# A change to a kernel

A Trainium2 kernel in raw Bass. Each change is traced through the code before it is run; then its result is given, and at the end why.

## The inputs

From the reference program:

~~~python
kernel_name = 'mk_perceiver_d1_seqx_r2_2ac3cc'
~~~

The reference program's inputs, by name, type and shape:

~~~text
x: float32 [8, 64, 512]
ctx_1024: float32 [8, 512, 512]
L0_xattn_Wq: float32 [512, 512]
L0_xattn_bq: float32 [512]
L0_xattn_Wk: float32 [512, 512]
L0_xattn_bk: float32 [512]
L0_xattn_Wv: float32 [512, 512]
L0_xattn_bv: float32 [512]
L0_xattn_Wo: float32 [512, 512]
L0_xattn_bo: float32 [512]
L0_attn_w_qkv: float32 [512, 1536]
L0_attn_proj_matrix: float32 [16, 32, 128]
L0_attn_w_out: float32 [512, 512]
L0_attn_b_out: float32 [512]
L0_ffn_gate_w: float32 [16, 512]
L0_ffn_Wg: float32 [16, 1024, 512]
L0_ffn_Wu: float32 [16, 1024, 512]
L0_ffn_Wd: float32 [16, 512, 1024]
L0_ffn_Ws_g: float32 [1024, 512]
L0_ffn_Ws_u: float32 [1024, 512]
L0_ffn_Ws_d: float32 [512, 1024]
~~~

## The kernel

This version passes the check below. Parts that the changes do not touch are left out, as marked.

~~~python
from contextlib import ExitStack
import numpy as np
import concourse.bass as bass
from concourse import mybir
F32 = mybir.dt.float32
F32R = mybir.dt.float32r
U32 = mybir.dt.uint32
ALU = mybir.AluOpType
ACT = mybir.ActivationFunctionType
AX = mybir.AxisListType
P = 128
B, L, S, D = 8, 64, 512, 512
H, HD, FEAT = 16, 32, 128
E, CAP, FF = 16, 8, 1024
TOK = B * L
NT = TOK // P
KT = D // P
NS = S // P
NF = FF // P
HPT = P // HD
PAIRS = H // 2
SLOTS = B * CAP
KVW = 48
LGW = 96
EPS = 1e-5
BANK = 512
def perceiver_block(nc, x_d, ctx_d, wq_d, bq_d, wk_d, bk_d, wv_d, bv_d, wo_d, bo_d, wqkv_d, proj_d,
                    wout_d, bout_d, gate_d, wg_d, wu_d, wd_d, wsg_d, wsu_d, wsd_d, out_d):
    main = ExitStack()
    with main:
        def sb(stack, name, shape, dt=F32):
            return stack.enter_context(nc.sbuf_tensor(name, shape, dt))
        def sem(name):
            return main.enter_context(nc.semaphore(name))
# ... lines 35 to 38 left out
        xn_T = sb(main, "xn_T", [P, KT, TOK])
# ... lines 40 to 123 left out
        def qkv_cols(part):
            if part < 4:
                return slice(0, KT), slice(D + P * part, D + P * (part + 1))
            if part < 8:
                return slice(part - 4, part - 3), slice(2 * D, 3 * D)
            return slice(0, KT), slice(P * (part - 8), P * (part - 7))
        moe = ExitStack()
        ws_g = sb(moe, "ws_g", [P, KT, FF])
# ... lines 132 to 134 left out
        ws_d = sb(moe, "ws_d", [P, NF, D])
# ... lines 136 to 147 left out
        hid = sb(moe, "hid", [P, 2, BANK])
# ... lines 149 to 158 left out
        hid_T = sb(moe, "hid_T", [P, 2, KT, P])
# ... lines 160 to 168 left out
        w_g, w_u, w_d = (w_g0, w_g1), (w_u0, w_u1), (w_d0, w_d1)
        score_T = give[:].rearrange("p b l -> p (b l)")[0:E]
        moe.close()
        ps = main.enter_context(nc.psum_tensor("ps", [P, 8, BANK], F32))
        def bank(n):
            return ps[:, n, :]
# ... lines 175 to 179 left out
        wg_in, wu_in, wd_in = ([sem(f"{n}_in{i}") for i in range(2)] for n in ("wg", "wu", "wd"))
        wsg_in, wsu_in, wsd_in = sem("wsg_in"), sem("wsu_in"), sem("wsd_in")
# ... lines 182 to 211 left out
        g_ps, u_ps, gelu_done, hid_done = sem("g_ps"), sem("u_ps"), sem("gelu_done"), sem("hid_done")
        hidT_ps, hidT_done, down_ps, half_done, eo_done = (
            sem("hidT_ps"), sem("hidT_done"), sem("down_ps"), sem("half_done"), sem("eo_done"))
        eo_sent = [sem(f"eo_sent{i}") for i in range(2)]
        sx_done = sem("sx_done")
        y_ps, y_done, out_sent = sem("y_ps"), sem("y_done"), sem("out_sent")
        PROJ, TRANS, AV = (0, 1), ((2, 3), (5, 6)), 4
        SCORE = (5, 6, 7, 2, 5, 6, 7, 3)
        GROUP = PAIRS // 2
        FIRST_K = 4
        EARLY_V = 2
        LN_BANK, RES_BANK = (2, 4, 0), (0, 4)
        ATT_BANK = (0, 1, 2, 7)
        LIN_ORDER = [("p", 8, 0), ("k", 0, 0), ("k", 0, 1), ("p", 9, 0), ("k", 0, 2), ("k", 0, 3), ("p", 10, 0), ("p", 11, 0)]
# ... lines 226 to 230 left out
        def act_relus(u):
            return u % 2 == 0 or u >= NT * KT
        for t in range(NT):
            LIN_ORDER += [("q", 2 + t // 2, 2 * t % 4), ("q", 2 + t // 2, 2 * t % 4 + 1), ("att", 0, t)]
        LIN_ORDER += [("att", 1, t) for t in range(NT)]
        QKV_BY = [("dve",)] * 4 + [("act", "dve")] * 4 + [("dve",)] * 4
        QUARTER = FF // 4
        SHARED = [("s", t, q * QUARTER, QUARTER) for t in range(NT) for q in range(4)]
        ITEMS, REST = SHARED[:2], SHARED[2:]
        for e in range(E):
            ITEMS.append(("e", e))
            for _ in range(2 if e == E - 3 else 1 if 0 < e < E - 3 else 0):
                ITEMS.append(REST.pop(0))
        AT = {item: n for n, item in enumerate(ITEMS)}
        LAST = len(ITEMS) - 1
        Y_BANK = [n for n in range(8) if n not in (2 * (LAST % 2), 2 * (LAST % 2) + 1, 4 + LAST % 2, 6 + LAST % 2)]
        def eo_rows(e):
            halves = slice(0, SLOTS), slice(SLOTS, P)
            return halves[e % 2], halves[1 - e % 2]
        def width(n):
            return ITEMS[n][3] if ITEMS[n][0] == "s" else BANK
        def shared_before(n):
            return sum(item[0] == "s" for item in ITEMS[:n])
        def qkv_bank(n):
            return n % 4 if n < 8 else n - 4
        def qkv_count(n, who):
            return sum(who in by for by in QKV_BY[:n + 1])
        block = main.enter_context(nc.Block())
        @block.sync
        def _(sp):
# ... lines 261 to 282 left out
            sp.wait_ge(qkv_lo_pool, 2 * KT)
            sp.dma_start(ws_g[:], wsg_d).then_inc(wsg_in, 16)
            sp.wait_ge(kv_ps, NT * KT)
            sp.dma_start(ws_u[:], wsu_d).then_inc(wsu_in, 16)
            sp.dma_start(w_u0[:], wu_d[0]).then_inc(wu_in[0], 16)
            sp.dma_start(w_d0[:], wd_d[0]).then_inc(wd_in[0], 16)
            sp.dma_start(ws_d[:], wsd_d).then_inc(wsd_in, 16)
            sp.wait_ge(att_done, 2 * NT)
            sp.dma_start(w_g0[:], wg_d[0]).then_inc(wg_in[0], 16)
            def expert_load(kind, e):
                tiles, src, arrived, used = {"g": (w_g, wg_d, wg_in, g_ps), "u": (w_u, wu_d, wu_in, u_ps),
                                             "d": (w_d, wd_d, wd_in, down_ps)}[kind]
                if e >= 2:
                    sp.wait_ge(used, AT["e", e - 2] + 1)
                sp.dma_start(tiles[e % 2][:], src[e]).then_inc(arrived[e % 2], 16)
            for kind in "gud":
                expert_load(kind, 1)
# ... lines 300 to 307 left out
        def _(pool):
# ... lines 309 to 311 left out
            pool.iota(iota_p[:], [[0, 1]], base=0, channel_multiplier=1,
                      allow_small_or_imprecise_dtypes=True).then_inc(consts, 1)
            pool.wait_ge(consts, 4)
            for hh in range(HPT):
# ... lines 316 to 319 left out
            def add_row_bias(i, row_bias):
                pool.wait_ge(xn_done, NT * (i + 1))
                for t in range(NT):
                    pool.tensor_tensor(x[:, t, :], x[:, t, :], row_bias[:], ALU.add).then_inc(xbias_done, 1)
            for dt in range(KT):
                pool.wait_ge(w_hi, KT + dt + 1)
# ... lines 326 to 338 left out
            for part in range(4, 12):
                tiles, cols = qkv_cols(part)
                pool.wait_ge(qkv_hi_done, part + 1)
                pool.tensor_tensor(wqkv_lo[:, tiles, cols], w_qkv[:, tiles, cols],
                                   wqkv_hi[:, tiles, cols].bitcast(F32), ALU.subtract).then_inc(qkv_lo_pool, 1)
            pool.wait_ge(rows_in, 32)
            add_row_bias(1, bout_rows)
# ... lines 346 to 351 left out
        def _(act):
            def ln_std(k, tiles=range(NT)):
                for t in tiles:
                    act.wait_ge(stats_done, NT * k + t + 1)
                    act.activation(std[:, t:t + 1], var_eps[:, t:t + 1], ACT.Sqrt).then_inc(std_done, 1)
            def ln_copy(k):
                for dt in (0, 2):
                    act.wait_ge(xnT_ps, KT * k + dt + 1)
                    act.copy(xn_T[:, dt, :], bank(LN_BANK[k] + dt)).then_inc(xnT_act, 1)
            def xn_high(k):
                for dt in range(KT):
                    act.wait_ge(xnT_ps, KT * k + dt + 1)
                    act.copy(xn_hi[:, dt, :], bank(LN_BANK[k] + dt)).then_inc(xn_hi_done, 1)
            def ctx_high(b, par):
                act.wait_ge(ctx_in, b * 16)
                act.copy(ctx_hi[:, par], ctx_raw[:]).then_inc(ctx_hi_done, 1)
            def first_high():
                for dt in range(KT):
                    act.wait_ge(wk_in[dt], 16)
                    act.copy(wk_hi[:, dt], wk_raw[:, dt]).then_inc(w_hi, 1)
                    act.wait_ge(ctx0_in[dt], 16)
                    act.copy(ctx_hi[:, 0, dt], ctx_raw[:, dt]).then_inc(ctx_hi_done, 1)
            def v_out(b, st):
                act.wait_ge(v_ps, b * NS + st + 1)
                act.copy(v_s[:, st, :], bank(PROJ[st % 2])).then_inc(v_done, 1)
            def k_out(b, ht, first=False):
                act.wait_ge(k_ps, b * KT + ht + 1)
                act.activation(k_T[:, ht, :], bank(FIRST_K + ht if first else PROJ[ht % 2]), ACT.Identity,
                               bias=bias_k[:, ht:ht + 1], scale=1.0).then_inc(k_done, 1)
            def q_out(ht):
                act.wait_ge(q_ps, ht + 1)
                act.activation(q_T[:, ht, :], bank(2 + ht), ACT.Identity,
                               bias=bias_q_scaled[:, ht:ht + 1], scale=HD ** -0.5).then_inc(q_done, 1)
            def probs_T_out(b, tiles=range(KT)):
                for ht in tiles:
                    act.wait_ge(pT_ps, b * PAIRS + 2 * ht + 1)
                    act.copy(probs_T[:, ht % 2, 0].rearrange("p s c -> p (s c)"), bank(TRANS[ht % 2][0])).then_inc(pT_done[0], 1)
            def values_and_exponents(b, early=0):
                for g in range(2):
                    for i in range(GROUP):
                        p = GROUP * g + i
                        act.wait_ge(max_done, b * PAIRS + p + 1)
                        act.activation(probs[:, p, :], bank(SCORE[p]), ACT.Exp, bias=neg_max[:, p:p + 1], scale=1.0,
                                       accum_out=row_sum[:, p:p + 1]).then_inc(exp_done, 1)
                        if i >= 2 and 2 * g + i - 2 + early < NS:
                            v_out(b, 2 * g + i - 2 + early)
# ... lines 398 to 401 left out
            for dt in range(KT):
                act.copy(wv_hi[:, dt], wv_raw[:, dt]).then_inc(w_hi, 1)
            k_out(0, 0, first=True)
            k_out(0, 1, first=True)
# ... lines 406 to 408 left out
            for dt in range(KT):
                act.copy(wq_hi[:, dt], wq_raw[:, dt]).then_inc(w_hi, 1)
            act.wait_ge(wv_split, KT)
            v_out(0, 0)
# ... lines 413 to 421 left out
            values_and_exponents(0, EARLY_V)
            def step(b, par, more=True):
                if more:
                    ctx_high(b + 1, 1 - par)
                k_out(b, 0)
                k_out(b, 1)
                k_out(b, 2)
                probs_T_out(b - 1, (0, 1))
                k_out(b, 3)
                probs_T_out(b - 1, (2, 3))
                values_and_exponents(b)
# ... lines 433 to 437 left out
            def qkv_high(parts):
                for part in parts:
                    tiles, cols = qkv_cols(part)
                    act.copy(wqkv_hi[:, tiles, cols], w_qkv[:, tiles, cols]).then_inc(qkv_hi_done, 1)
            def heads_high(n, halves, ht):
                act.wait_ge(qkv_ps, n + 1)
                for pr in range(2):
                    rows = slice(64 * pr, 64 * (pr + 1))
                    act.copy(halves[rows, ht, pr, :], ps[rows, qkv_bank(n), :]).then_inc(high_done, 1)
            ln_std(1)
            act.wait_ge(x_done, NT)
# ... lines 449 to 480 left out
            for dt in (0, 2):
                act.wait_ge(attT_ps, dt + 1)
                act.copy(att_T[:, dt, :], bank(ATT_BANK[dt])).then_inc(attT_act, 1)
            ln_std(2)
            ln_copy(2)
            act.wait_ge(lsub_done, 1)
            act.activation(logit[:], logit[:], ACT.Exp).then_inc(lexp_done, 1)
            def item_gelu(n):
                act.wait_ge(g_ps, n + 1)
                w = width(n)
                act.activation(hid[:, n % 2, 0:w], ps[:, 2 * (n % 2), 0:w], ACT.Gelu).then_inc(gelu_done, 1)
            def send(n):
                if ITEMS[n][0] == "s":
                    return
                e = ITEMS[n][1]
                act.wait_ge(eo_done, e + 1)
                for b in range(B):
                    act.dma_start(eo_slot[CAP * e:CAP * (e + 1), b, :],
                                  eo[SLOTS * (e % 2) + CAP * b:SLOTS * (e % 2) + CAP * (b + 1), :]).then_inc(eo_sent[e % 2], 16)
            def item_out(n):
                act.wait_ge(hidT_ps, n + 1)
                w = width(n)
                act.copy(hid_T[:, n % 2].rearrange("p j c -> p (j c)")[:, 0:w], ps[:, 4 + n % 2, 0:w]).then_inc(hidT_done, 1)
                if 0 < n < LAST:
                    send(n - 1)
                if n == LAST:
                    act.wait_ge(down_ps, n + 1)
                    act.copy(hid[0:64, n % 2, :], ps[0:64, 6 + n % 2, :]).then_inc(last_done[0], 1)
                elif ITEMS[n][0] == "e":
                    e = ITEMS[n][1]
                    act.wait_ge(down_ps, n + 1)
                    if e >= 2:
                        act.wait_ge(eo_sent[e % 2], 16 * B * (e // 2))
                    mine, other = eo_rows(e)
                    act.copy(eo[mine, :], ps[other, 6 + n % 2, :]).then_inc(half_done, 1)
            item_gelu(0)
            item_gelu(1)
            for g in range(2 * KT):
                half = slice(32 * (g % 2), 32 * (g % 2 + 1))
                act.wait_ge(slot_ps, g + 1)
                act.copy(x_slot[:, g // 2, :, half].rearrange("p e (t s) -> p t e s", t=2),
                         bank(5 + 2 * (g % 2)).rearrange("p (t e s) -> p t e s", t=2, e=E)).then_inc(slot_done, 1)
            item_out(0)
            for n in range(2, LAST):
                item_gelu(n)
                item_out(n - 1)
            item_out(LAST - 1)
# ... lines 528 to 531 left out
        def _(dve):
            links = [0]
            def link(ins):
                links[0] += 1
                ins.then_inc(chain, 1)
                dve.wait_ge(chain, links[0])
            def ln_stats(t):
                link(dve.bn_stats(stats[:, t, :], x[:, t, :]))
                link(dve.bn_aggr(mean_var[:, t, :], stats[:, t, :]))
                dve.tensor_scalar(var_eps[:, t:t + 1], mean_var[:, t, 1:2], EPS, None, ALU.add).then_inc(stats_done, 1)
            def ln_rows(k, t, xn):
                r, v, w = rstd[:, t:t + 1], var_eps[:, t:t + 1], newton[:, t:t + 1]
                dve.wait_ge(std_done, NT * k + t + 1)
                link(dve.reciprocal(r, std[:, t:t + 1]))
                link(dve.scalar_tensor_tensor(out=w, in0=r, scalar=r, in1=v, op0=ALU.mult, op1=ALU.mult))
                link(dve.tensor_scalar(w, w, -0.5, 1.5, ALU.mult, ALU.add))
                link(dve.tensor_tensor(r, r, w, ALU.mult))
                dve.tensor_scalar(xn[:, t, :], x[:, t, :], mean_var[:, t, 0:1], r,
                                  ALU.subtract, ALU.mult).then_inc(xn_done, 1)
            def residual_ln(k, xn):
                for t in range(NT):
                    dve.wait_ge(xbias_done, NT * (k - 1) + t + 1)
                    dve.wait_ge(res_ps, NT * (k - 1) + t + 1)
                    dve.tensor_tensor(x[:, t, :], bank(RES_BANK[k - 1] + t), x[:, t, :], ALU.add).then_inc(x_done, 1)
                    dve.wait_ge(x_done, NT * (k - 1) + t + 1)
                    ln_stats(t)
                    ln_rows(k, t, xn)
            def ln_copy(k):
                for dt in (1, 3):
                    dve.wait_ge(xnT_ps, KT * k + dt + 1)
                    dve.tensor_copy(xn_T[:, dt, :], bank(LN_BANK[k] + dt)).then_inc(xnT_dve, 1)
            def xn_low(k, lo):
                for dt in range(KT):
                    dve.wait_ge(xn_hi_done, KT * k + dt + 1)
                    dve.tensor_tensor(lo[:, dt, :], bank(LN_BANK[k] + dt), xn_hi[:, dt, :].bitcast(F32),
                                      ALU.subtract).then_inc(xn_split, 1)
            def ctx_low(b, par):
                dve.wait_ge(ctx_hi_done, b + KT)
                dve.tensor_tensor(ctx_lo[:, par], ctx_raw[:], ctx_hi[:, par].bitcast(F32),
                                  ALU.subtract).then_inc(ctx_split, 1)
            def w_low(n, lo, raw, hi):
                dve.wait_ge(w_hi, n)
                dve.tensor_tensor(lo, raw, hi.bitcast(F32), ALU.subtract).then_inc(w_split, 1)
            def first_low():
                for dt in range(KT):
                    w_low(dt + 1, wk_lo[:, dt], wk_raw[:, dt], wk_hi[:, dt])
                    dve.wait_ge(ctx_hi_done, dt + 1)
                    dve.tensor_tensor(ctx_lo[:, 0, dt], ctx_raw[:, dt], ctx_hi[:, 0, dt].bitcast(F32),
                                      ALU.subtract).then_inc(ctx_split, 1)
            def q_out(ht):
                dve.wait_ge(q_ps, ht + 1)
                dve.tensor_scalar(q_T[:, ht, :], bank(2 + ht), bias_q[:, ht:ht + 1], HD ** -0.5,
                                  ALU.add, ALU.mult).then_inc(q_done, 1)
            def probs_T_out(b, tiles=range(KT)):
                for ht in tiles:
                    dve.wait_ge(pT_ps, b * PAIRS + 2 * ht + 2)
                    dve.tensor_copy(probs_T[:, ht % 2, 1].rearrange("p s c -> p (s c)"), bank(TRANS[ht % 2][1])).then_inc(pT_done[1], 1)
            def o_out(b):
                dve.wait_ge(o_ps, b * KT + KT)
                dve.tensor_tensor(o_T[:, :, bass.ds(b * L, L)],
                                  bank(AV)[:, 0:KT * L].rearrange("p (t l) -> p t l", l=L),
                                  bias_v[:].unsqueeze(2).to_broadcast([P, KT, L]), ALU.add).then_inc(o_done, 1)
            def normalise(b, p):
                dve.wait_ge(exp_done, b * PAIRS + p + 1)
                dve.reciprocal(row_inv[:, p:p + 1], row_sum[:, p:p + 1]).then_inc(inv_done, 1)
                dve.wait_ge(inv_done, b * PAIRS + p + 1)
                dve.tensor_scalar(probs[:, p, :], probs[:, p, :], row_inv[:, p:p + 1], None,
                                  ALU.mult).then_inc(prob_done, 1)
            def softmax(b):
                for g in range(2):
                    dve.wait_ge(score_ps, 2 * b + g + 1)
                    for i in range(GROUP):
                        p = GROUP * g + i
                        dve.tensor_reduce(neg_max[:, p:p + 1], bank(SCORE[p]), AX.X, ALU.max,
                                          negate=True).then_inc(max_done, 1)
                    for i in range(GROUP):
                        normalise(b, GROUP * g + i)
# ... lines 609 to 625 left out
            def step(b, par, more=True):
                if more:
                    ctx_low(b + 1, 1 - par)
                probs_T_out(b - 1)
                o_out(b - 1)
                softmax(b)
# ... lines 632 to 638 left out
            def qkv_low(part):
                tiles, cols = qkv_cols(part)
                dve.wait_ge(qkv_hi_done, part + 1)
                dve.tensor_tensor(wqkv_lo[:, tiles, cols], w_qkv[:, tiles, cols],
                                  wqkv_hi[:, tiles, cols].bitcast(F32), ALU.subtract).then_inc(qkv_lo_dve, 1)
            highs = [0]
            def heads_low(n, halves, ht):
                for pr in range(2):
                    rows, to = slice(64 * pr, 64 * (pr + 1)), slice(64 * (1 - pr), 64 * (2 - pr))
                    highs[0] += 1
                    dve.wait_ge(high_done, highs[0])
                    ins = dve.tensor_tensor(halves[to, ht, pr, :], ps[rows, qkv_bank(n), :],
                                            halves[rows, ht, pr, :].bitcast(F32), ALU.subtract)
                ins.then_inc(qkv_dve, 1)
# ... lines 653 to 669 left out
            for kind, i, r in LIN_ORDER:
                if kind in "kq":
# ... lines 672 to 675 left out
                    if act_relus(u):
                        dve.wait_ge(frelu_done, sum(act_relus(v) for v in range(u + 1)))
                        dve.scalar_tensor_tensor(out=dst, in0=exps[:, u % 3, :], scalar=1.0,
                                                 in1=relus[:, u % 3, :], op0=ALU.min,
                                                 op1=ALU.add).then_inc(feat_done, 1)
                    else:
                        link(dve.tensor_scalar(exps[:, u % 3, :], exps[:, u % 3, :], 1.0, None, ALU.min))
                        dve.scalar_tensor_tensor(out=dst, in0=bank(u % 3), scalar=0.0, in1=exps[:, u % 3, :],
                                                 op0=ALU.max, op1=ALU.add).then_inc(feat_done, 1)
                    u += 1
                elif kind == "p":
# ... lines 687 to 716 left out
            def over_experts(v):
                return v[:].unsqueeze(2).to_broadcast([P, NT, E])
            def item_hidden(n):
                dve.wait_ge(gelu_done, n + 1)
                dve.wait_ge(u_ps, n + 1)
                w = width(n)
                dve.tensor_tensor(hid[:, n % 2, 0:w], hid[:, n % 2, 0:w], ps[:, 2 * (n % 2) + 1, 0:w],
                                  ALU.mult).then_inc(hid_done, 1)
            def item_sum(n):
                kind, i = ITEMS[n][:2]
                if kind == "s":
                    if shared_before(n):
                        dve.wait_ge(sx_done, shared_before(n))
                    dve.wait_ge(down_ps, n + 1)
                    dve.tensor_tensor(x[:, i, :], bank(6 + n % 2), x[:, i, :], ALU.add).then_inc(sx_done, 1)
                elif n == LAST:
                    dve.wait_ge(down_ps, n + 1)
                    dve.tensor_copy(hid[64:P, n % 2, :], ps[64:P, 6 + n % 2, :]).then_inc(last_done[1], 1)
                else:
                    dve.wait_ge(half_done, i + 1)
                    mine, _ = eo_rows(i)
                    dve.tensor_tensor(eo[mine, :], ps[mine, 6 + n % 2, :], eo[mine, :], ALU.add).then_inc(eo_done, 1)
            dve.wait_ge(logit_ps, 1)
            got = ps[:, 6, 0:NT * LGW].rearrange("p (t c) -> p t c", t=NT)[:, :, 0:E]
# ... lines 741 to 758 left out
            own = ident[0:E, 0:E].unsqueeze(2).to_broadcast([E, E, SLOTS])
            def spread(src, dst):
                flat = src[:].rearrange("e b c -> e (b c)").unsqueeze(1).to_broadcast([E, E, SLOTS])
                dve.tensor_tensor(dst[0:E], flat, own, ALU.mult).then_inc(spread_done, 1)
            spread(top_f, spread_i)
            pick2 = pick[:].rearrange("p e s -> p (e s)")
# ... lines 765 to 767 left out
                dve.tensor_scalar(pick2[:, cols], bank(4 + i), iota_p[:, 0:1], None, ALU.is_equal).then_inc(pick_done, 1)
            spread(top_w, spread_w)
            item_hidden(0)
            item_hidden(1)
            dve.wait_ge(pick_done, 2)
            for i in range(2):
                dve.wait_ge(pick_ps, i + 3)
# ... lines 775 to 785 left out
            for i in range(2):
                dve.wait_ge(give_ps, i + 1)
                for par in range(2):
                    src = bank(5 + 2 * i).rearrange("p (b u l) -> p b u l", u=2, l=L).rearrange(
                        "p (t v) u l -> p t v u l", v=2)[:, :, par, par, :]
                    dst = give[:, 4 * i:4 * (i + 1), :].rearrange("p (t v) l -> p t v l", v=2)[:, :, par, :]
                    dve.tensor_copy(dst, src).then_inc(give_done, 1)
            dve.wait_ge(give_ps, 3)
            dve.tensor_copy(give_last[:].rearrange("p t c -> p (t c)"), bank(4)).then_inc(give_done, 1)
            for n in range(2, LAST):
                item_hidden(n)
                item_sum(n - 1)
            item_sum(LAST - 1)
            item_hidden(LAST)
            item_sum(LAST)
            dve.wait_ge(sx_done, len(SHARED))
            for t in range(NT):
                dve.wait_ge(y_ps, t + 1)
                dve.tensor_tensor(x[:, t, :], bank(Y_BANK[t]), x[:, t, :], ALU.add).then_inc(y_done, 1)
        @block.tensor
        def _(pe):
            def ln_transpose(k, xn):
                for t in range(NT):
                    pe.wait_ge(xn_done, NT * k + t + 1)
                    for dt in range(KT):
                        ins = pe.transpose(ps[:, LN_BANK[k] + dt, P * t:P * (t + 1)], xn[:, t, P * dt:P * (dt + 1)],
                                           ident[:])
                        if t == NT - 1:
                            ins.then_inc(xnT_ps, 1)
            def product3(dst, lhs, rhs):
                (l_hi, l_lo), (r_hi, r_lo) = lhs, rhs
                for dt in range(KT):
                    for i, (a, c) in enumerate(((l_hi, r_hi), (l_hi, r_lo), (l_lo, r_hi))):
                        ins = pe.matmul(dst, a(dt), c(dt), start=(dt == 0 and i == 0), stop=(dt == KT - 1 and i == 2))
                return ins
            def first_keys():
                for dt in range(KT):
                    pe.wait_ge(w_split, dt + 1)
                    pe.wait_ge(ctx_split, dt + 1)
                    for ht in range(KT):
                        cols = slice(P * ht, P * (ht + 1))
                        for i, (w, c) in enumerate(((wk_hi, ctx_hi), (wk_hi, ctx_lo), (wk_lo, ctx_hi))):
                            ins = pe.matmul(bank(FIRST_K + ht), w[:, dt, cols], c[:, 0, dt, :],
                                            start=(dt == 0 and i == 0), stop=(dt == KT - 1 and i == 2))
                        if dt == KT - 1:
                            ins.then_inc(k_ps, 1)
            def project_k(b, par, tiles=range(KT)):
                pe.wait_ge(ctx_split, b + KT)
                for ht in tiles:
                    if ht >= 2:
                        pe.wait_ge(k_done, b * KT + ht - 1)
                    else:
                        pe.wait_ge(v_done, b * NS + ht - 1)
                    cols = slice(P * ht, P * (ht + 1))
                    product3(bank(PROJ[ht % 2]),
                             (lambda dt: wk_hi[:, dt, cols], lambda dt: wk_lo[:, dt, cols]),
                             (lambda dt: ctx_hi[:, par, dt, :], lambda dt: ctx_lo[:, par, dt, :])).then_inc(k_ps, 1)
            def project_v(b, par, st, first=False):
                if st >= 2:
                    pe.wait_ge(v_done, b * NS + st - 1)
                elif first:
                    pe.wait_ge(wv_split, KT)
                else:
                    pe.wait_ge(k_done, b * KT + st + 3)
                cols = slice(P * st, P * (st + 1))
                product3(bank(PROJ[st % 2]),
                         (lambda dt: ctx_hi[:, par, dt, cols], lambda dt: ctx_lo[:, par, dt, cols]),
                         (lambda dt: wv_hi[:, dt, :], lambda dt: wv_lo[:, dt, :])).then_inc(v_ps, 1)
            def score_group(b, g):
                for t in range(2):
                    ht = 2 * g + t
                    for j in range(HPT):
                        rows, side = slice(HD * j, HD * (j + 1)), (j + t) % 2
                        ins = pe.matmul(ps[L * side:L * (side + 1), SCORE[2 * ht + j // 2], :],
                                        q_T[rows, ht, L * b:L * (b + 1)], k_T[rows, ht, :], start=True, stop=True)
                ins.then_inc(score_ps, 1)
# ... lines 862 to 874 left out
            def probs_transpose(b, ht):
                if ht == 0:
                    pe.wait_ge(exp_done, b * PAIRS + PAIRS)
                for pr in range(2):
                    pe.wait_ge(prob_done, b * PAIRS + 2 * ht + pr + 1)
                    if ht >= 2:
                        pe.wait_ge(pT_done[pr], b * KT + ht - 1)
                    for st in range(NS):
                        ins = pe.transpose(ps[:, TRANS[ht % 2][pr], P * st:P * (st + 1)],
                                           probs[:, 2 * ht + pr, P * st:P * (st + 1)], ident[:])
                    ins.then_inc(pT_ps, 1)
            def attend(b, ht):
                for pr in range(2):
                    pe.wait_ge(pT_done[pr], b * KT + ht + 1)
                for st in range(NS):
                    for j in range(HPT):
                        pr, side = j // 2, (j + ht) % 2
                        cols = slice(P * ht + HD * j, P * ht + HD * (j + 1))
                        ins = pe.matmul(ps[HD * j:HD * (j + 1), AV, L * ht:L * (ht + 1)], v_s[:, st, cols],
                                        probs_T[:, ht % 2, pr, st, L * side:L * (side + 1)],
                                        start=(st == 0), stop=(st == NS - 1), skip_group_check=True)
                ins.then_inc(o_ps, 1)
            def attention(b):
                pe.wait_ge(v_done, b * NS + NS)
                attend(b, 0)
                attend(b, 1)
                probs_transpose(b, 2)
                probs_transpose(b, 3)
                attend(b, 2)
                attend(b, 3)
# ... lines 905 to 921 left out
            def step(b, par):
                project_k(b, par, range(KT - 1))
                probs_transpose(b - 1, 0)
                probs_transpose(b - 1, 1)
                project_k(b, par, (KT - 1,))
                attention(b - 1)
                values_and_scores(b, par)
# ... lines 929 to 933 left out
            def residual(k, rows_T, w):
                for t in range(NT):
                    for dt in range(KT):
                        ins = pe.matmul(bank(RES_BANK[k] + t), rows_T[:, dt, P * t:P * (t + 1)], w[:, dt, :],
                                        start=(dt == 0), stop=(dt == KT - 1))
                    ins.then_inc(res_ps, 1)
# ... lines 940 to 943 left out
            def qkv_out(n):
                if "act" in QKV_BY[n]:
                    pe.wait_ge(qkv_act, qkv_count(n, "act"))
                if "dve" in QKV_BY[n]:
                    pe.wait_ge(qkv_dve, qkv_count(n, "dve"))
            def qkv_project(n):
# ... lines 950 to 953 left out
                else:
                    pe.wait_ge(qkv_lo_pool, 4 if n < 8 else n - 3)
                w_part = wqkv_hi, wqkv_lo
                xn_part = xn_hi, xn_lo
# ... lines 958 to 971 left out
            for kind, i, r in LIN_ORDER:
# ... lines 973 to 1006 left out
                else:
                    for done in kv_done:
                        pe.wait_ge(done, NT * KT // 2)
                    pe.wait_ge(feat_done, 16 + 8 * (i + 1))
                    if a >= 2:
# ... lines 1012 to 1029 left out
            ln_transpose(2, xn_moe)
            pe.wait_ge(xnT_act, 2)
            pe.wait_ge(xnT_dve, 2)
            def item_up(n, weights, shared, off, in_, shared_in, done):
                dst = 2 * (n % 2) + off
                if ITEMS[n][0] == "e":
                    e = ITEMS[n][1]
                    pe.wait_ge(in_[e % 2], 16 * (e // 2 + 1))
                    for dt in range(KT):
                        for fh in range(2):
                            ins = pe.matmul(ps[64 * fh:64 * (fh + 1), dst, :], x_slot[:, dt, e, :],
                                            weights[e % 2][:, dt, BANK * fh:BANK * (fh + 1)],
                                            start=(dt == 0), stop=(dt == KT - 1), skip_group_check=True)
                else:
                    _, t, f, w = ITEMS[n]
                    pe.wait_ge(shared_in, 16)
                    for dt in range(KT):
                        ins = pe.matmul(ps[:, dst, 0:w], xn_T[:, dt, P * t:P * (t + 1)], shared[:, dt, f:f + w],
                                        start=(dt == 0), stop=(dt == KT - 1))
                ins.then_inc(done, 1)
            def item_gate(n):
                item_up(n, w_g, ws_g, 0, wg_in, wsg_in, g_ps)
            def item_value(n):
                item_up(n, w_u, ws_u, 1, wu_in, wsu_in, u_ps)
            def item_transpose(n):
                pe.wait_ge(hid_done, n + 1)
                for j in range(width(n) // P):
                    ins = pe.transpose(ps[:, 4 + n % 2, P * j:P * (j + 1)], hid[:, n % 2, P * j:P * (j + 1)], ident[:])
                ins.then_inc(hidT_ps, 1)
            def item_down(n):
                pe.wait_ge(hidT_done, n + 1)
                if ITEMS[n][0] == "e":
                    e = ITEMS[n][1]
                    pe.wait_ge(wd_in[e % 2], 16 * (e // 2 + 1))
                    for j in range(KT):
                        for fh in range(2):
                            ins = pe.matmul(ps[64 * fh:64 * (fh + 1), 6 + n % 2, :],
                                            hid_T[:, n % 2, j, 64 * fh:64 * (fh + 1)], w_d[e % 2][:, KT * fh + j, :],
                                            start=(j == 0), stop=(j == KT - 1), skip_group_check=True)
                else:
                    tiles = width(n) // P
                    pe.wait_ge(wsd_in, 16)
                    for j in range(tiles):
                        ins = pe.matmul(bank(6 + n % 2), hid_T[:, n % 2, j, :], ws_d[:, ITEMS[n][2] // P + j, :],
                                        start=(j == 0), stop=(j == tiles - 1))
                ins.then_inc(down_ps, 1)
            pe.wait_ge(gate_in, 16)
            for t in range(NT):
                for dt in range(KT):
                    ins = pe.matmul(ps[:, 6, LGW * t:LGW * (t + 1)], xn_T[:, dt, P * t:P * (t + 1)], gate[:, dt, :],
                                    start=(dt == 0), stop=(dt == KT - 1))
            ins.then_inc(logit_ps, 1)
            item_gate(0)
            pe.wait_ge(score_done, 1)
            for t in range(NT):
                ins = pe.transpose(ps[0:E, 7, P * t:P * (t + 1)], logit[:, t, :], ident[:])
            ins.then_inc(scoreT_ps, 1)
            item_value(0)
            item_gate(1)
            def to_all_rows(src, banks):
                for i in range(2):
                    pe.matmul(bank(banks[i]), ones[:], src[:].rearrange("p e s -> p (e s)")[:, BANK * i:BANK * (i + 1)],
                              start=True, stop=True).then_inc(pick_ps, 1)
            pe.wait_ge(spread_done, 1)
            to_all_rows(spread_i, (4, 5))
            item_value(1)
            pe.wait_ge(pick_done, 2)
            for g in range(2 * KT):
                if g >= 2:
# ... lines 1099 to 1103 left out
                ins.then_inc(slot_ps, 1)
            pe.wait_ge(spread_done, 2)
            to_all_rows(spread_w, (6, 4))
            pe.wait_ge(slot_done, 2 * KT)
            item_gate(2)
            pe.wait_ge(pick_done, 4)
            item_transpose(0)
            item_down(0)
            for b in range(B):
                ins = pe.transpose(ps[:, 5 + 2 * (b // 4), P * (b % 4):P * (b % 4 + 1)],
                                   pick_w[:, b].rearrange("p e c -> p (e c)"), ident[:])
                if b % 4 == 3:
                    ins.then_inc(give_ps, 1)
            pe.wait_ge(last_T_done, NT)
            for t in range(NT):
                ins = pe.transpose(ps[:, 4, P * t:P * (t + 1)], give_last_T[:, t].rearrange("p h s -> p (h s)"), ident[:])
            ins.then_inc(give_ps, 1)
            pe.wait_ge(give_done, 5)
# ... lines 1122 to 1142 left out
            for t in range(NT):
                pe.matmul(bank(Y_BANK[t]), give_last[:, t, :], hid[:, LAST % 2, :], start=False, stop=True,
                          skip_group_check=True).then_inc(y_ps, 1)
def rows_first(w, tiles):
    return np.ascontiguousarray(w.reshape(*w.shape[:-2], tiles, P, w.shape[-1]).swapaxes(-3, -2))
def kernel(**inputs):
# ... lines 1149 to 1177 left out
    args = [nc.dram_tensor(f"in_{k}", v.shape, mybir.dt.from_np(v.dtype), kind="ExternalInput").ap() for k, v in arrays.items()]
    out = nc.dram_tensor("out", (TOK, D), F32, kind="ExternalOutput").ap()
# ... lines 1180 to 1183 left out
~~~

## The check

Each version is built for the chip and then run in the instruction-level simulator with its race detector on. The run must end, and the outputs must be finite and agree with the reference within bounds. A version can fail by a data race, a semaphore race, a deadlock, NaN or inf, wrong values, a read of memory that it has not written, or a refusal by the build. The simulator fills memory that was never written with NaN and refuses most reads of bytes that still belong to an earlier tile. The race detector takes semaphore waits and drains, with what follows from them, as order. Queue order serves between TensorE's matmuls and transposes, except in the row-tile case below; on another engine it does not order a compute instruction's write after an earlier compute instruction's read, whatever the distance. It also counts as data races, when nothing orders them, two engines on one PSUM bank and 32-partition quadrant, reads included; two matmuls from different row tiles of one tiling mode into one bank and quadrant; and two Pool instructions in which different Q7 cores both read or both write the same 16 partitions, the cores being counted from each operand's start partition. A wait on an engine's compute instruction covers its earlier compute instructions. Most reads of SBUF or PSUM bytes last written under another tensor's name are refused, padding included.

## Change 1, to the kernel above

~~~diff
--- before.py
+++ after.py
@@ -234,12 +234,11 @@
             LIN_ORDER += [("q", 2 + t // 2, 2 * t % 4), ("q", 2 + t // 2, 2 * t % 4 + 1), ("att", 0, t)]
         LIN_ORDER += [("att", 1, t) for t in range(NT)]
         QKV_BY = [("dve",)] * 4 + [("act", "dve")] * 4 + [("dve",)] * 4
-        QUARTER = FF // 4
-        SHARED = [("s", t, q * QUARTER, QUARTER) for t in range(NT) for q in range(4)]
+        SHARED = [("s", i) for i in range(NF)]
         ITEMS, REST = SHARED[:2], SHARED[2:]
         for e in range(E):
             ITEMS.append(("e", e))
-            for _ in range(2 if e == E - 3 else 1 if 0 < e < E - 3 else 0):
+            if e % 2 and REST:
                 ITEMS.append(REST.pop(0))
         AT = {item: n for n, item in enumerate(ITEMS)}
         LAST = len(ITEMS) - 1
@@ -247,10 +246,16 @@
         def eo_rows(e):
             halves = slice(0, SLOTS), slice(SLOTS, P)
             return halves[e % 2], halves[1 - e % 2]
-        def width(n):
-            return ITEMS[n][3] if ITEMS[n][0] == "s" else BANK
+        def is_expert(n):
+            return ITEMS[n][0] == "e"
         def shared_before(n):
             return sum(item[0] == "s" for item in ITEMS[:n])
+        def experts_upto(n):
+            return n + 1 - shared_before(n + 1)
+        def downs_upto(n):
+            return experts_upto(n) + NT * shared_before(n + 1)
+        def shared_down_bank(n, t):
+            return (4, 6)[t % 2] + n % 2
         def qkv_bank(n):
             return n % 4 if n < 8 else n - 4
         def qkv_count(n, who):
@@ -293,7 +298,8 @@
                 tiles, src, arrived, used = {"g": (w_g, wg_d, wg_in, g_ps), "u": (w_u, wu_d, wu_in, u_ps),
                                              "d": (w_d, wd_d, wd_in, down_ps)}[kind]
                 if e >= 2:
-                    sp.wait_ge(used, AT["e", e - 2] + 1)
+                    n = AT["e", e - 2]
+                    sp.wait_ge(used, downs_upto(n) if kind == "d" else n + 1)
                 sp.dma_start(tiles[e % 2][:], src[e]).then_inc(arrived[e % 2], 16)
             for kind in "gud":
                 expert_load(kind, 1)
@@ -487,10 +493,9 @@
             act.activation(logit[:], logit[:], ACT.Exp).then_inc(lexp_done, 1)
             def item_gelu(n):
                 act.wait_ge(g_ps, n + 1)
-                w = width(n)
-                act.activation(hid[:, n % 2, 0:w], ps[:, 2 * (n % 2), 0:w], ACT.Gelu).then_inc(gelu_done, 1)
+                act.activation(hid[:, n % 2, :], bank(2 * (n % 2)), ACT.Gelu).then_inc(gelu_done, 1)
             def send(n):
-                if ITEMS[n][0] == "s":
+                if not is_expert(n):
                     return
                 e = ITEMS[n][1]
                 act.wait_ge(eo_done, e + 1)
@@ -498,29 +503,30 @@
                     act.dma_start(eo_slot[CAP * e:CAP * (e + 1), b, :],
                                   eo[SLOTS * (e % 2) + CAP * b:SLOTS * (e % 2) + CAP * (b + 1), :]).then_inc(eo_sent[e % 2], 16)
             def item_out(n):
-                act.wait_ge(hidT_ps, n + 1)
-                w = width(n)
-                act.copy(hid_T[:, n % 2].rearrange("p j c -> p (j c)")[:, 0:w], ps[:, 4 + n % 2, 0:w]).then_inc(hidT_done, 1)
+                if is_expert(n):
+                    act.wait_ge(hidT_ps, experts_upto(n))
+                    act.copy(hid_T[:, n % 2].rearrange("p j c -> p (j c)"), bank(4 + n % 2)).then_inc(hidT_done, 1)
                 if 0 < n < LAST:
                     send(n - 1)
                 if n == LAST:
-                    act.wait_ge(down_ps, n + 1)
+                    act.wait_ge(down_ps, downs_upto(n))
                     act.copy(hid[0:64, n % 2, :], ps[0:64, 6 + n % 2, :]).then_inc(last_done[0], 1)
-                elif ITEMS[n][0] == "e":
+                elif is_expert(n):
                     e = ITEMS[n][1]
-                    act.wait_ge(down_ps, n + 1)
+                    act.wait_ge(down_ps, downs_upto(n))
                     if e >= 2:
                         act.wait_ge(eo_sent[e % 2], 16 * B * (e // 2))
                     mine, other = eo_rows(e)
                     act.copy(eo[mine, :], ps[other, 6 + n % 2, :]).then_inc(half_done, 1)
             item_gelu(0)
-            item_gelu(1)
             for g in range(2 * KT):
                 half = slice(32 * (g % 2), 32 * (g % 2 + 1))
                 act.wait_ge(slot_ps, g + 1)
                 act.copy(x_slot[:, g // 2, :, half].rearrange("p e (t s) -> p t e s", t=2),
                          bank(5 + 2 * (g % 2)).rearrange("p (t e s) -> p t e s", t=2, e=E)).then_inc(slot_done, 1)
+            item_gelu(1)
             item_out(0)
+            act.wait_ge(down_ps, downs_upto(0))
             for n in range(2, LAST):
                 item_gelu(n)
                 item_out(n - 1)
@@ -719,18 +725,18 @@
             def item_hidden(n):
                 dve.wait_ge(gelu_done, n + 1)
                 dve.wait_ge(u_ps, n + 1)
-                w = width(n)
-                dve.tensor_tensor(hid[:, n % 2, 0:w], hid[:, n % 2, 0:w], ps[:, 2 * (n % 2) + 1, 0:w],
+                dve.tensor_tensor(hid[:, n % 2, :], hid[:, n % 2, :], bank(2 * (n % 2) + 1),
                                   ALU.mult).then_inc(hid_done, 1)
             def item_sum(n):
                 kind, i = ITEMS[n][:2]
                 if kind == "s":
                     if shared_before(n):
-                        dve.wait_ge(sx_done, shared_before(n))
-                    dve.wait_ge(down_ps, n + 1)
-                    dve.tensor_tensor(x[:, i, :], bank(6 + n % 2), x[:, i, :], ALU.add).then_inc(sx_done, 1)
+                        dve.wait_ge(sx_done, NT * shared_before(n))
+                    for t in range(NT):
+                        dve.wait_ge(down_ps, downs_upto(n) - NT + t + 1)
+                        dve.tensor_tensor(x[:, t, :], bank(shared_down_bank(n, t)), x[:, t, :], ALU.add).then_inc(sx_done, 1)
                 elif n == LAST:
-                    dve.wait_ge(down_ps, n + 1)
+                    dve.wait_ge(down_ps, downs_upto(n))
                     dve.tensor_copy(hid[64:P, n % 2, :], ps[64:P, 6 + n % 2, :]).then_inc(last_done[1], 1)
                 else:
                     dve.wait_ge(half_done, i + 1)
@@ -768,7 +774,6 @@
                 dve.tensor_scalar(pick2[:, cols], bank(4 + i), iota_p[:, 0:1], None, ALU.is_equal).then_inc(pick_done, 1)
             spread(top_w, spread_w)
             item_hidden(0)
-            item_hidden(1)
             dve.wait_ge(pick_done, 2)
             for i in range(2):
                 dve.wait_ge(pick_ps, i + 3)
@@ -790,6 +795,7 @@
                         "p (t v) u l -> p t v u l", v=2)[:, :, par, par, :]
                     dst = give[:, 4 * i:4 * (i + 1), :].rearrange("p (t v) l -> p t v l", v=2)[:, :, par, :]
                     dve.tensor_copy(dst, src).then_inc(give_done, 1)
+            item_hidden(1)
             dve.wait_ge(give_ps, 3)
             dve.tensor_copy(give_last[:].rearrange("p t c -> p (t c)"), bank(4)).then_inc(give_done, 1)
             for n in range(2, LAST):
@@ -798,7 +804,7 @@
             item_sum(LAST - 1)
             item_hidden(LAST)
             item_sum(LAST)
-            dve.wait_ge(sx_done, len(SHARED))
+            dve.wait_ge(sx_done, NT * len(SHARED))
             for t in range(NT):
                 dve.wait_ge(y_ps, t + 1)
                 dve.tensor_tensor(x[:, t, :], bank(Y_BANK[t]), x[:, t, :], ALU.add).then_inc(y_done, 1)
@@ -1030,9 +1036,9 @@
             ln_transpose(2, xn_moe)
             pe.wait_ge(xnT_act, 2)
             pe.wait_ge(xnT_dve, 2)
-            def item_up(n, weights, shared, off, in_, shared_in, done):
+            def item_up(n, weights, shared, off, in_, shared_in, done, steps=range(KT)):
                 dst = 2 * (n % 2) + off
-                if ITEMS[n][0] == "e":
+                if is_expert(n):
                     e = ITEMS[n][1]
                     pe.wait_ge(in_[e % 2], 16 * (e // 2 + 1))
                     for dt in range(KT):
@@ -1041,24 +1047,28 @@
                                             weights[e % 2][:, dt, BANK * fh:BANK * (fh + 1)],
                                             start=(dt == 0), stop=(dt == KT - 1), skip_group_check=True)
                 else:
-                    _, t, f, w = ITEMS[n]
+                    f = P * ITEMS[n][1]
                     pe.wait_ge(shared_in, 16)
-                    for dt in range(KT):
-                        ins = pe.matmul(ps[:, dst, 0:w], xn_T[:, dt, P * t:P * (t + 1)], shared[:, dt, f:f + w],
+                    for dt in steps:
+                        ins = pe.matmul(bank(dst), shared[:, dt, f:f + P], xn_T[:, dt, :],
                                         start=(dt == 0), stop=(dt == KT - 1))
+                    if steps[-1] < KT - 1:
+                        return
                 ins.then_inc(done, 1)
-            def item_gate(n):
-                item_up(n, w_g, ws_g, 0, wg_in, wsg_in, g_ps)
+            def item_gate(n, steps=range(KT)):
+                item_up(n, w_g, ws_g, 0, wg_in, wsg_in, g_ps, steps)
             def item_value(n):
                 item_up(n, w_u, ws_u, 1, wu_in, wsu_in, u_ps)
             def item_transpose(n):
                 pe.wait_ge(hid_done, n + 1)
-                for j in range(width(n) // P):
+                if not is_expert(n):
+                    return
+                for j in range(KT):
                     ins = pe.transpose(ps[:, 4 + n % 2, P * j:P * (j + 1)], hid[:, n % 2, P * j:P * (j + 1)], ident[:])
                 ins.then_inc(hidT_ps, 1)
             def item_down(n):
-                pe.wait_ge(hidT_done, n + 1)
-                if ITEMS[n][0] == "e":
+                if is_expert(n):
+                    pe.wait_ge(hidT_done, experts_upto(n))
                     e = ITEMS[n][1]
                     pe.wait_ge(wd_in[e % 2], 16 * (e // 2 + 1))
                     for j in range(KT):
@@ -1066,33 +1076,34 @@
                             ins = pe.matmul(ps[64 * fh:64 * (fh + 1), 6 + n % 2, :],
                                             hid_T[:, n % 2, j, 64 * fh:64 * (fh + 1)], w_d[e % 2][:, KT * fh + j, :],
                                             start=(j == 0), stop=(j == KT - 1), skip_group_check=True)
+                    ins.then_inc(down_ps, 1)
                 else:
-                    tiles = width(n) // P
                     pe.wait_ge(wsd_in, 16)
-                    for j in range(tiles):
-                        ins = pe.matmul(bank(6 + n % 2), hid_T[:, n % 2, j, :], ws_d[:, ITEMS[n][2] // P + j, :],
-                                        start=(j == 0), stop=(j == tiles - 1))
-                ins.then_inc(down_ps, 1)
+                    for t in range(NT):
+                        if t >= 2:
+                            pe.wait_ge(sx_done, NT * shared_before(n) + t - 1)
+                        pe.matmul(bank(shared_down_bank(n, t)), hid[:, n % 2, P * t:P * (t + 1)], ws_d[:, ITEMS[n][1], :],
+                                  start=True, stop=True).then_inc(down_ps, 1)
             pe.wait_ge(gate_in, 16)
             for t in range(NT):
                 for dt in range(KT):
                     ins = pe.matmul(ps[:, 6, LGW * t:LGW * (t + 1)], xn_T[:, dt, P * t:P * (t + 1)], gate[:, dt, :],
                                     start=(dt == 0), stop=(dt == KT - 1))
             ins.then_inc(logit_ps, 1)
-            item_gate(0)
+            item_gate(0, range(2))
             pe.wait_ge(score_done, 1)
             for t in range(NT):
                 ins = pe.transpose(ps[0:E, 7, P * t:P * (t + 1)], logit[:, t, :], ident[:])
             ins.then_inc(scoreT_ps, 1)
+            item_gate(0, range(2, KT))
             item_value(0)
-            item_gate(1)
             def to_all_rows(src, banks):
                 for i in range(2):
                     pe.matmul(bank(banks[i]), ones[:], src[:].rearrange("p e s -> p (e s)")[:, BANK * i:BANK * (i + 1)],
                               start=True, stop=True).then_inc(pick_ps, 1)
             pe.wait_ge(spread_done, 1)
             to_all_rows(spread_i, (4, 5))
-            item_value(1)
+            item_gate(1, range(1))
             pe.wait_ge(pick_done, 2)
             for g in range(2 * KT):
                 if g >= 2:
@@ -1104,17 +1115,20 @@
                 ins.then_inc(slot_ps, 1)
             pe.wait_ge(spread_done, 2)
             to_all_rows(spread_w, (6, 4))
+            item_gate(1, range(1, KT))
             pe.wait_ge(slot_done, 2 * KT)
             item_gate(2)
+            item_transpose(0)
             pe.wait_ge(pick_done, 4)
-            item_transpose(0)
             item_down(0)
             for b in range(B):
                 ins = pe.transpose(ps[:, 5 + 2 * (b // 4), P * (b % 4):P * (b % 4 + 1)],
                                    pick_w[:, b].rearrange("p e c -> p (e c)"), ident[:])
                 if b % 4 == 3:
                     ins.then_inc(give_ps, 1)
+            item_value(1)
             pe.wait_ge(last_T_done, NT)
+            pe.wait_ge(sx_done, NT)
             for t in range(NT):
                 ins = pe.transpose(ps[:, 4, P * t:P * (t + 1)], give_last_T[:, t].rearrange("p h s -> p (h s)"), ident[:])
             ins.then_inc(give_ps, 1)
~~~

### Trace

1. Hunks in order.
 - `SHARED` becomes 8 items `("s", i)`. `ITEMS` is rebuilt, so `AT`, `LAST` and `Y_BANK` follow.
 - `width` goes; `is_expert`, `experts_upto`, `downs_upto` and `shared_down_bank` arrive.
 - SP's `expert_load` uses a new `down_ps` target for kind "d".
 - ACT: gelu is full width, there is no transpose copy for shared items, `item_gelu(1)` moves behind the slot copies, and a new `down_ps` wait follows `item_out(0)`.
 - DVE: `item_hidden` is full width, `item_sum` does four adds per shared item, `item_hidden(1)` moves behind the give copies, and the final wait is `NT * len(SHARED)`.
 - PE: shared gate and value products come out transposed, gate products can be split by `steps`, shared items skip transposes, and the down step is four matmuls over two banks. The prologue is reordered and gains a `sx_done` wait.

2. Item list. NF = 8. `ITEMS` = s0, s1, e0, e1, s2, e2, e3, s3, e4, e5, s4, e6, e7, s5, e8, e9, s6, e10, e11, s7, e12, e13, e14, e15, so LAST = 23. Before, 2 + 16 + 14 = 32 items gave LAST = 31. Both are odd, so `Y_BANK` stays [0, 1, 4, 6], and the item before LAST is e14 both times. All eight shared items are placed: after e11 only e13 and e15 could take one, and `REST` is empty by then.

3. Arithmetic of the shared expert. `shared[:, dt, f:f + P]` is [128, 128] and `xn_T[:, dt, :]` is [128, 512], so the product is [128 hidden, 512 tokens] in one bank. The down product takes `hid[:, n % 2, P*t:P*(t+1)]`, [128 hidden, 128 tokens], against `ws_d[:, i, :]`, [128, 512]: tokens by D. `rows_first` puts hidden row P*i + p at [p, i], which agrees with f = P*i. Each is full contraction over one hidden tile, and x sums the eight tiles. All operands are SBUF F32 and the outputs PSUM F32, 512 columns, one bank as the Trainium skill on PSUM requires.

4. Do the counts agree? n=0: `downs_upto` = 0 + 4 = 4. n=1: 8. n=2 (e0): 1 + 8 = 9. n=4 (s2): 2 + 12 = 14, so its four waits are 11 to 14. n=23: 16 + 32 = 48. `hidT_ps` at n=2 is 1, at n=23 is 16, matching one increment per expert item. `sx_done` ends at 32 = NT * 8. The SP wait for e2's down weights is `downs_upto(2)` = 9, exactly e0's last down matmul. The counts agree.

5. Do the split gate accumulations survive? `item_gate(0, range(2))` starts bank 0; only bank 7 is written before `range(2, KT)` continues. `item_gate(1, range(1))` starts bank 2; the slot and row broadcasts write 5, 7, 6 and 4 before the rest. The Trainium skill on PSUM says a starting matmul clears bits only in its own bank, so neither sum is cut. `steps[-1] < KT - 1` returns without an increment on the first halves only.

6. Is bank 0 free for `item_gate(2)`? `slot_done` at 2*KT is waited first, and ACT runs `item_gelu(0)` before the slot copies. Closed by `pe.wait_ge(slot_done, 2 * KT)`.

7. Prologue banks. `item_down(0)` writes 4, 6, 4, 6. Readers of the weight broadcasts in 6 and 4 are covered by `pick_done` 4. For t=2 the wait is `sx_done` >= 1, for t=3 >= 2, each freeing its bank. The later `give_last_T` transposes write bank 4, last read by the add for t=2; `pe.wait_ge(sx_done, NT)` covers it. Item 1 uses 5 and 7, read by the give copies; `give_done` 5 precedes the loop. Item 2's transposes use bank 4, read by the `give_last` copy, also within `give_done` 5.

8. Can the prologue deadlock? `item_down(0)` now needs `item_sum(0)` to progress. Its call is not printed; lines 775 to 785 hold the DVE code between the pick weights and the give waits. The printed loop starts with `item_sum(1)`, so sum 0 sits earlier. `item_hidden(1)` needs `u_ps` 2, from `item_value(1)` behind `item_down(0)`, and on DVE it stands after the waits `give_ps` 1 and 2, which PE raises before `item_value(1)`. `item_gelu(1)` needs `g_ps` 2, raised before PE's `slot_done` wait; the slot copies precede gelu 1 without needing it. ACT's new wait for `down_ps` 4 follows and needs no later ACT work: `item_out(0)` is empty. No cycle in the printed part.

9. Middle trips, PSUM. Shared n=4 uses banks 4 and 6. Item 2 was e0: its transposed copy was read by ACT under `hidT_done`, its bank 6 by ACT and DVE. DVE runs `item_sum(2)` before `item_hidden(4)`, and that sum waits `half_done`. `item_transpose(4)` still executes `pe.wait_ge(hid_done, n + 1)` before returning, covering these. Expert n=6 transposes into bank 4 after `hid_done` 7, behind `item_sum(4)` with its four reads. Closed.

10. Middle trips, `hid`. A shared down matmul now reads `hid[:, n % 2]` directly, and `item_gelu(n+2)` overwrites it. Does ACT wait for that read? `item_out(n)` for shared n no longer waits on `hidT_ps`; only `g_ps` >= n+3 remains. For n=0, `item_gate(2)` precedes `item_down(0)`, and the added `down_ps` 4 wait closes it. For n=1, 4, ..., 19 the order rests on `item_gate(n+2)` being issued behind `item_down(n)`, in PE lines 1122 to 1142, which are left out. The increment of a later PE matmul covers earlier PE reads, since the Trainium skill states that matmuls complete in program order.

11. Same lines, another question: DVE runs `item_hidden(n+1)` before `item_sum(n)`, and `item_down(n)` for t=2 waits for that sum. `item_value(n+1)` and `item_gate(n+1)` must therefore come before `item_down(n)`. The printed prologue already issues gate 2 and value 1 before the loop; value 2 is in the omitted lines. Not guessed. The moved `item_hidden(1)` and the single extra ACT wait treat exactly the two prologue exceptions, which fits a loop of value, then down, then gate.

12. x and `eo`. Successive shared items add to the same x rows; `dve.wait_ge(sx_done, NT * shared_before(n))` orders them. For `eo`, `send` of the expert two earlier is issued at the next item's `item_out`, before the reuse wait; e12 to e14 are consecutive items and still satisfy it. The last item's `hid` halves are rewritten after `down_ps` 48, past its transposes. Full-width `hid` is written by gelu before any read.

13. Weighing. All printed counts, banks and shapes close. The riskiest new access is PE's direct read of `hid` in the shared down step against gelu n+2; for item 0 `act.wait_ge(down_ps, downs_upto(0))` closes it, for later ones the unseen loop order decides, with a race if gate comes first and a hang if value comes late. No printed line shows either, so the forecast is that this version passes.

Verdict before the run: it passes the check (chance of passing: 77 in 100).

### Result

The version passed the check. It also gave the right result on a Trainium2 chip.

## Why change 1 passed

A near version failed with a data race:

~~~text
RaceCondition: Single-core race (core 0)
WRITE(hid) without proper synchronization with prior op READ(hid) which is PE instruction #2237, but this WRITE is only synchronized with PE instructions through #2236.
Prior Instruction I-4798 :  PE Matmult wait:S[wsd_in]>=16 out=[dt.float32@ps_set+2048:[[4096, 128], [1, 512]]] in=[dt.float32@ws_d_set:[[4096, 128], [1, 512]], dt.float32@hid_set:[[1024, 128], [1, 128]]] start_tensor_calc=True stop_tensor_calc=True tile_size=(128, 128) tile_position=(0, 0)  update:S[down_ps]++1
[cut]
~~~

From that version to this one:

~~~diff
--- before.py
+++ after.py
@@ -527,4 +527,5 @@
             item_gelu(1)
             item_out(0)
+            act.wait_ge(down_ps, downs_upto(0))
             for n in range(2, LAST):
                 item_gelu(n)
~~~

The change lets PE read shared items straight from `hid`: `hid[:, n % 2, P * t:P * (t + 1)]` in `item_down`. Before, ACT's wait on `hidT_ps` and its copy put the PE transposes, the last readers of `hid`, ahead of the next gelu into the same half. For shared items that wait is gone.

The weak place is item 0. PE issues `item_gate(2)` before `item_down(0)`, so the `g_ps` >= 3 that `item_gelu(2)` waits for says nothing about the down matmuls. `item_gelu(2)` writes `hid[:, 0, :]`, which those four matmuls read. `act.wait_ge(down_ps, downs_upto(0))` waits for 4, all four of them.

The near version lacks that line. Its message names the read: out at `ps` offset 2048, which is 2048 / 512 = bank 4; `ws_d` and `hid` at offset 0. That is `item_down(0)`, t = 0. The writer is not named; `item_gelu(2)` is likely, with #2236 likely the last matmul of `item_gate(2)`.

The rule comes from the check: a compute instruction's write must be ordered behind an earlier read by waits or drains, with what follows from them. The Trainium skill's in-order completion of matmuls makes a PE matmul's increment cover earlier matmuls, not later ones. For later shared items the order rests on the PE loop, which is left out.

The trace in hindsight. Step 10 decided it: it asked what orders `item_gelu(n+2)` behind the down matmul's read and closed item 0 with the added wait; the near run shows that wait is needed. One overstatement there: "only `g_ps` >= n+3 remains". From n = 4 on, `item_out(n)` also calls `send(n - 1)`, which waits on `eo_done` (for n = 4, `eo_done` >= 2); that does not cover `item_down(n)`, so the conclusion stands.

Steps 10 and 11 rested on the left-out PE loop for n = 1, 4, 7, 10, 13, 16 and 19, and step 8 on the unprinted call of `item_sum(0)`. The pass settles in the simulator that these orders neither race nor hang. The chip run showed the right result.

To carry over. When a change makes a matmul read a double-buffered tile directly and drops the copy whose wait ordered the next write, check for each trip, prologue first, that the next writer's wait is met by an increment on that matmul or on a later compute instruction of PE, or by what follows from one.
